# Second FFN matmul reworked: both experts' W2 streamed per hidden half, bias added last, and the PSUM output columns and table transpose moved to match

A Trainium2 kernel in raw Bass, reviewed for correctness before it was run.

## The reference

~~~python
import numpy as np
import jax
import jax.numpy as jnp
def _softmax(x, axis=-1):
    return jax.nn.softmax(x, axis=axis)
def _gelu(x):
    return jax.nn.gelu(x, approximate=True)
def _silu(x):
    return jax.nn.silu(x)
def _sigmoid(x):
    return jax.nn.sigmoid(x)
def _layernorm(x, axis=-1, eps=1e-05):
    m = jnp.mean(x, axis=axis, keepdims=True)
    v = jnp.var(x, axis=axis, keepdims=True)
    return (x - m) / jnp.sqrt(v + eps)
def _scatter_add(tgt, idx, src, axis=0):
    return tgt.at[idx].add(src)
def _segment_sum(src, seg, n):
    return jax.ops.segment_sum(src, seg, n)
kernel_name = 'mk_metaformer_d1_conv_nhwc256_r4_10b186'
def setup_inputs(seed: int=0):
    np.random.seed(seed)
    _w = jnp.asarray
    def _rec_inputs():
        import jax
        import jax.numpy as jnp
        _gk = jax.random.key(seed)
        x = -0.000125 + 0.9999 * jax.random.normal(jax.random.fold_in(_gk, 1), (32, 16, 16, 64), jnp.float32)
        return x
    x = _rec_inputs()
    def _L0_conv_setup():
        import jax, jax.numpy as jnp
        import numpy as np
        from jax import lax
        HEADS, DK, DV, WSZ = (8, 32, 32, 8)
        SCALE = DK ** (-0.5)
        def _conv(t, w):
            return lax.conv_general_dilated(t, w, (1, 1), 'SAME', dimension_numbers=('NHWC', 'HWIO', 'NHWC'))
        key = jax.random.key(seed)
        ks = jax.random.split(key, 8)
        B, H, W, C = (32, 16, 16, 64)
        s1 = 1.0 / np.sqrt(C)
        s3 = 1.0 / np.sqrt(9 * C)
        return {'x': jax.random.normal(ks[0], (B, H, W, C), jnp.float32), 'w_q': jax.random.normal(ks[1], (1, 1, C, DK * HEADS), jnp.float32) * s1, 'w_k': jax.random.normal(ks[2], (1, 1, C, DK * HEADS), jnp.float32) * s1, 'w_v': jax.random.normal(ks[3], (1, 1, C, DV * HEADS), jnp.float32) * s1, 'w_local': jax.random.normal(ks[4], (3, 3, DV * HEADS, DV * HEADS), jnp.float32) * s3, 'b_local': jnp.zeros((DV * HEADS,), jnp.float32), 'w_out': jax.random.normal(ks[5], (1, 1, DV * HEADS, C), jnp.float32) * s1, 'b_out': jnp.zeros((C,), jnp.float32)}
    _L0_conv_all = _L0_conv_setup()
    _L0_conv_in = {k: v for k, v in _L0_conv_all.items() if k in ('w_q', 'w_k', 'w_v', 'w_local', 'b_local', 'w_out', 'b_out')}
    del _L0_conv_all
    def _L0_ffn_setup():
        import jax, jax.numpy as jnp
        import numpy as np
        TOP_K = 2
        key = jax.random.key(seed)
        ks = jax.random.split(key, 4)
        B, L, D, H, E = (8, 1024, 64, 256, 8)
        s = 0.02
        return {'x': jax.random.normal(ks[0], (B, L, D), jnp.float32), 'Wg': jax.random.normal(ks[1], (D, E), jnp.float32) * s, 'bg': jnp.zeros((E,), jnp.float32), 'W1': jax.random.normal(ks[2], (E, D, H), jnp.float32) * s, 'b1': jnp.zeros((E, H), jnp.float32), 'W2': jax.random.normal(ks[3], (E, H, D), jnp.float32) * s, 'b2': jnp.zeros((E, D), jnp.float32)}
    _L0_ffn_all = _L0_ffn_setup()
    _L0_ffn_in = {k: v for k, v in _L0_ffn_all.items() if k in ('Wg', 'bg', 'W1', 'b1', 'W2', 'b2')}
    del _L0_ffn_all
    return {'x': x, 'L0_conv_w_q': _L0_conv_in['w_q'], 'L0_conv_w_k': _L0_conv_in['w_k'], 'L0_conv_w_v': _L0_conv_in['w_v'], 'L0_conv_w_local': _L0_conv_in['w_local'], 'L0_conv_b_local': _L0_conv_in['b_local'], 'L0_conv_w_out': _L0_conv_in['w_out'], 'L0_conv_b_out': _L0_conv_in['b_out'], 'L0_ffn_Wg': _L0_ffn_in['Wg'], 'L0_ffn_bg': _L0_ffn_in['bg'], 'L0_ffn_W1': _L0_ffn_in['W1'], 'L0_ffn_b1': _L0_ffn_in['b1'], 'L0_ffn_W2': _L0_ffn_in['W2'], 'L0_ffn_b2': _L0_ffn_in['b2']}
def reference(x, L0_conv_w_q, L0_conv_w_k, L0_conv_w_v, L0_conv_w_local, L0_conv_b_local, L0_conv_w_out, L0_conv_b_out, L0_ffn_Wg, L0_ffn_bg, L0_ffn_W1, L0_ffn_b1, L0_ffn_W2, L0_ffn_b2):
    import jax
    import jax.numpy as jnp
    def _L0_conv_ref(x, w_q, w_k, w_v, w_local, b_local, w_out, b_out):
        import jax, jax.numpy as jnp
        import numpy as np
        from jax import lax
        HEADS, DK, DV, WSZ = (8, 32, 32, 8)
        SCALE = DK ** (-0.5)
        def _conv(t, w):
            return lax.conv_general_dilated(t, w, (1, 1), 'SAME', dimension_numbers=('NHWC', 'HWIO', 'NHWC'))
        B, H, W, C = x.shape
        nx, ny = (H // WSZ, W // WSZ)
        q = _conv(x, w_q)
        k = _conv(x, w_k)
        v = _conv(x, w_v)
        local_out = _conv(v, w_local) + b_local
        def to_windows(t, d):
            t = t.reshape(B, nx, WSZ, ny, WSZ, HEADS, d)
            return t.transpose(0, 1, 3, 5, 2, 4, 6).reshape(B * nx * ny, HEADS, WSZ * WSZ, d)
        qw, kw, vw = (to_windows(q, DK), to_windows(k, DK), to_windows(v, DV))
        dots = jnp.einsum('bhid,bhjd->bhij', qw, kw) * SCALE
        attn = jax.nn.softmax(dots, axis=-1)
        out = jnp.einsum('bhij,bhjd->bhid', attn, vw)
        out = out.reshape(B, nx, ny, HEADS, WSZ, WSZ, DV)
        out = out.transpose(0, 1, 4, 2, 5, 3, 6).reshape(B, H, W, HEADS * DV)
        out = out + local_out
        out = _conv(out, w_out) + b_out
        return out
    def _L0_ffn_ref(x, Wg, bg, W1, b1, W2, b2):
        import jax, jax.numpy as jnp
        import numpy as np
        TOP_K = 2
        B, L, D = x.shape
        E = W1.shape[0]
        xf = x.reshape(-1, D)
        gate_logits = xf @ Wg + bg
        top_w, top_i = jax.lax.top_k(gate_logits, TOP_K)
        top_w = jax.nn.softmax(top_w, axis=-1)
        w_dense = jnp.sum(jax.nn.one_hot(top_i, E, dtype=xf.dtype) * top_w[..., None], axis=1)
        out = jnp.zeros_like(xf)
        for e in range(E):
            h = jax.nn.gelu(xf @ W1[e] + b1[e], approximate=False)
            out = out + w_dense[:, e:e + 1] * (h @ W2[e] + b2[e])
        return out.reshape(B, L, D)
    def _gn(v, G=32, eps=1e-05):
        B_, H_, W_, C_ = v.shape
        g = v.reshape(B_, H_, W_, G, C_ // G)
        m = jnp.mean(g, axis=(1, 2, 4), keepdims=True)
        s = jnp.var(g, axis=(1, 2, 4), keepdims=True)
        return ((g - m) / jnp.sqrt(s + eps)).reshape(v.shape)
    def _ln_c(v, eps=1e-06):
        m = jnp.mean(v, axis=-1, keepdims=True)
        s = jnp.var(v, axis=-1, keepdims=True)
        return (v - m) / jnp.sqrt(s + eps)
    def _ln_t(v, eps=1e-05):
        m = jnp.mean(v, axis=-1, keepdims=True)
        s = jnp.var(v, axis=-1, keepdims=True)
        return (v - m) / jnp.sqrt(s + eps)
    def _to_tokens(v):
        B_, H_, W_, C_ = v.shape
        return v.reshape(B_, H_ * W_, C_)
    def _from_tokens(t, like):
        return t.reshape(like.shape)
    x = x + _L0_conv_ref(_ln_c(x), L0_conv_w_q, L0_conv_w_k, L0_conv_w_v, L0_conv_w_local, L0_conv_b_local, L0_conv_w_out, L0_conv_b_out)
    t = _to_tokens(x)
    t = t + _L0_ffn_ref(_ln_t(t), L0_ffn_Wg, L0_ffn_bg, L0_ffn_W1, L0_ffn_b1, L0_ffn_W2, L0_ffn_b2)
    x = _from_tokens(t, x)
    return x
_drawn_inputs = setup_inputs
def setup_inputs(seed=0):
    import zlib
    import numpy as np
    out = dict(_drawn_inputs(seed))
    spreads = {'L0_conv_b_local': (0.0, 0.1),
     'L0_conv_b_out': (0.0, 0.34),
     'L0_ffn_bg': (0.0, 0.654),
     'L0_ffn_b1': (0.0, 0.8),
     'L0_ffn_b2': (0.0, 0.492)}
    factors = {'L0_ffn_Wg': 3.725, 'L0_ffn_W1': 8.0, 'L0_ffn_W2': 8.0}
    for name, (base, spread) in spreads.items():
        noise = np.random.default_rng([zlib.crc32(name.encode()), seed]).standard_normal(out[name].shape)
        drawn = base * np.exp(spread * noise) if base else spread * noise
        out[name] = jnp.asarray(drawn.astype(out[name].dtype))
    for name, factor in factors.items():
        out[name] = (out[name] * factor).astype(out[name].dtype)
    return out
~~~

## The kernel before

This version passed the check below.

Parts that the change does not touch are left out, as marked.

~~~python
import itertools
import numpy as np
import concourse.bass as bass
from concourse import mybir
from contextlib import ExitStack
F32 = mybir.dt.float32
F16 = mybir.dt.float16
U32 = mybir.dt.uint32
ACT = mybir.ActivationFunctionType
ALU = mybir.AluOpType
AX = mybir.AxisListType
B, HI, WI, C = 32, 16, 16, 64
HEADS, DK, WSZ = 8, 32, 8
HC = HEADS * DK
E, HID = 8, 256
P = 128
WT = WSZ * WSZ
NT = B * HI * WI // P
TG = 4
NG = NT // TG
GT = TG * P
IG = GT // (HI * WI)
PAIRS = HEADS // 2
TAPS = 9
PADW = WI + 4
PADH = HI + 2
KH = HID // P
BT = 2 * TG
CLS = E * (E - 1) // 2
CAP = NT * P
DYN = NT - 1
BLOCKS = CLS + DYN
NOROW = NT * P
ROW = 2 * C + 4
# ... lines 35 to 37 left out
REC = R_B2 + C // 2
SLOTS = 22
REACH = 6
LANES = 16
GANG = 4
EPS_C, EPS_T = 1e-6, 1e-5
SCALE = DK ** -0.5
XS = 16.0
WS = 16.0
# ... lines 47 to 58 left out
def wait(eng, sem, value):
    if value > 0:
        eng.wait_ge(sem, value)
def steps(body, first, last):
    for s in range(first, last + 1):
        body(s)
TP = (TAPS + 1) // 2
QT = NT // 4
LOADS = (0, QT // 2, QT, 2 * QT, 3 * QT, NT)
LAST = NG + 3
BATCH = [(2 * b, 2) for b in range(NG // 2)]
NB = len(BATCH)
LATE = NG // 2 - 3
SHARED = NG // 2 - 2
def stats_slot(b):
    return 4 * (BATCH[b][0] + BATCH[b][1] + 1) + 2
STEADY = dict(norm=(1, 2, 3), halves=(4, 5, 6, 7), low=(6, 8), turned=9, xs=10, gate=10, gate_out=11, logits=11, top=(12, 12),
              index=(13, 13), classes=(13, 14), tanh=15, ranks=15, ranks_out=15, weights=16, place=17,
              send=(18, 19, 20, 21, 22, 23, 24, 25))
PLANS = {b: STEADY for b in range(3)}
# ... lines 79 to 92 left out
EARLY = 5
FIRST = TG * (BATCH[EARLY][0] + BATCH[EARLY][1]) - CLS
REST = DYN - FIRST
HEAD = 7
TABLE = FIRST + 5
# ... lines 98 to 103 left out
PAIR_OF = list(itertools.combinations(range(E), 2))
# ... lines 105 to 108 left out
def program(nc, x, w_q, w_k, w_v, w_local, b_local, w_out, b_out, wg, bg, w1, b2, w2b1, cst, cst16, rows_hbm, out):
    ctx = ExitStack()
    with ctx:
        def sb(name, shape, dt=F32):
            return ctx.enter_context(nc.sbuf_tensor(name, shape, dt))
        def sem(name):
            return ctx.enter_context(nc.semaphore(name))
# ... lines 116 to 210 left out
        x1 = rowb[:, :, C:2 * C]
        def records(flat, first, count):
            return [flat[:, first + k * 2 * REC:first + (k + 1) * 2 * REC].rearrange("p (x r) -> p x r", x=2) for k in range(count)]
        zf = zs[:].rearrange("p b t a c -> p (b t a c)")
# ... lines 215 to 225 left out
        RING = len(wcur)
        SENT_FROM = RING - 10
        banks = [ctx.enter_context(nc.psum_tensor(f"bank{i}", [P, 512], F32)) for i in range(8)]
# ... lines 229 to 352 left out
        vltb = [banks[3], banks[4], banks[3]]
        def half(bank):
            return bank[:, 0:256].bitcast(F16)
        def weights_of(j):
            if full_of(j) is None:
                lo, hi = PAIR_OF[j - FIRST]
# ... lines 359 to 366 left out
        def _(sp):
# ... lines 368 to 383 left out
            for h in range(2):
                sp.dma_start(wg_sb[h * C:(h + 1) * C, :], wg).then_inc(ffn_in, 16)
            sp.dma_start(wrec[:, :, R_W2:R_B2], w2b1).then_inc(ffn_in, 16)
            sp.wait_ge(cv_ready, 2)
            sp.dma_start(cv[C:P], cv[0:C]).then_inc(cv_in, 16)
# ... lines 389 to 393 left out
            for j in range(BLOCKS):
                d, k = full_of(j), j - FIRST
                if j == 0:
                    sp.wait_ge(table_ready, 1)
                    sp.wait_ge(sent[0], 16 * (FIRST + CLS))
                if k == 0:
                    sp.wait_ge(last_ready, 1)
                    sp.wait_ge(sent[1], 16 * (NT - FIRST - CLS))
                if d == FIRST:
                    sp.wait_ge(table_ready, 2)
# ... lines 404 to 408 left out
                if j >= SLOTS:
                    i = j - SLOTS
                    sp.wait_ge(stored[i % LANES], 16 * (i // LANES + 1))
                start = starts[(d if d is not None and d < FIRST else k if d is None else d - FIRST) % GANG]
                sp.dma_start(xr[:, j % SLOTS], rows_hbm[bass.ds(start, P), :]).then_inc(row_in[j % SLOTS], 16)
        @block.gpsimd
        def _(pool):
            nc.gpsimd.memset(ident[:], 0.0).then_inc(pool_step, 1)
            nc.gpsimd.memset(ones32[:], 1.0).then_inc(ident_ready, 1)
            pool.wait_ge(pool_step, 1)
            nc.gpsimd.affine_select(out=ident[:], in_=ident[:], compare_op=ALU.not_equal, fill=1.0, base=0,
                                    pattern=[[-1, P]], channel_multiplier=1).then_inc(ident_ready, 1)
            pool.wait_ge(ident_ready, 2)
            nc.gpsimd.tensor_copy(ident16[:], ident[:]).then_inc(ident_ready, 1)
            for w in range(2):
                pool.wait_ge(ident_ready, 3 + w)
# ... lines 425 to 466 left out
            def linked():
                pool.wait_ge(ln2_step, pool_n[0])
            def token_norm(b, part):
                n = TG * BATCH[b][1]
                lo, hi = tiles_of(b)[0], tiles_of(b)[-1] + 1
# ... lines 472 to 510 left out
            def send(b, k):
# ... lines 512 to 518 left out
                nc.gpsimd.indirect_dma_start(out=rows_hbm, out_offset=bass.IndirectOffsetOnAxis(ap=posu[:, t:t + 1], axis=0),
                                             in_=rowb[:, t], in_offset=None, bounds_check=CLS * CAP - 1,
                                             oob_is_err=False).then_inc(sent[int(b > EARLY)], 16)
            def body(g):
                nn = sh(g, 2)
# ... lines 524 to 549 left out
            for j in range(BLOCKS):
# ... lines 551 to 557 left out
                nc.gpsimd.indirect_dma_start(out=out, out_offset=bass.IndirectOffsetOnAxis(ap=idx_j, axis=0),
                                             in_=ob[:, j % LANES], in_offset=None, bounds_check=NT * P - 1,
                                             oob_is_err=False).then_inc(stored[j % LANES], 16)
            for k in range(LANES):
                pool.wait_ge(stored[k], 16 * len(range(k, BLOCKS, LANES)))
        @block.scalar
        def _(act):
            act.dma_start(wo_h[:], w_out[0, 0].rearrange("(h d) o -> d h o", d=DK)).then_inc(wout_in, 16)
            act.dma_start(wo_sb[:], w_out[0, 0].rearrange("(k i) o -> i k o", i=P)).then_inc(wout_in, 16)
            act.dma_start(cst_sb[:], cst).then_inc(cst_in, 16)
            act.dma_start(seq16[:], cst16).then_inc(cst_in, 16)
            act.wait_ge(wT_done, 1)
            nc.scalar.copy(wqT[:], banks[0][0:DK, :].rearrange("p (h c) -> p h c", h=HEADS)
                           .unsqueeze(2).broadcast_to([DK, HEADS, 2, C])).then_inc(qk_ready, 1)
            act.wait_ge(wT_done, 2)
            nc.scalar.copy(wvTh[:], banks[2][0:DK, :].rearrange("p (h c) -> p h c", h=HEADS)).then_inc(v_ready, 1)
            nc.scalar.copy(wvT[:], banks[3][:, 0:2 * C].rearrange("p (k c) -> p k c", k=2)).then_inc(v_ready, 1)
            act.wait_ge(sq_in, 1)
            nc.scalar.sqrt(vb[:, 0:QT // 2], va[:, 0:QT // 2]).then_inc(sq_done, 1)
# ... lines 577 to 589 left out
            def second_xs(b):
                n = TG * BATCH[b][1]
                wait(act, xt2_done, b + 1)
                wait(act, gate_done, b)
                nc.scalar.copy(xs2[:, 0:n * P], rt_bank(b)[:].bitcast(F16)[:, 0:n * P]).then_inc(xs2_ready, 1)
            def gate_out(b):
                n = TG * BATCH[b][1]
# ... lines 597 to 609 left out
            def conv_weights_out(u):
# ... lines 611 to 624 left out
                if u == 3:
                    act.wait_ge(cw_done, 1)
                    nc.scalar.mul(cv32[:, 8 * C:], banks[3][0:C, 0:C], WS).then_inc(cw_ready, 1)
                    act.wait_ge(cw_done, 2)
                    nc.scalar.mul(cv32[:, 0:8 * C], banks[4][0:C, :], WS).then_inc(cw_ready, 1)
            def body(g):
                nxt = sh(g, 1)
                for u in range(TG):
# ... lines 633 to 683 left out
                    if is_step(g, 3):
# ... lines 685 to 687 left out
                        if u == 3:
                            nc.scalar.copy(rec16[:, :, 2 * R_B2:2 * REC], b2s).then_inc(w1_high, 1)
                    prv = sh(g, -1)
                    if u == TG - 1 and real(prv):
# ... lines 692 to 725 left out
            for j in range(BLOCKS):
                wait(act, ffn2_done, j - 1)
                for q in range(4):
# ... lines 729 to 732 left out
                    nc.scalar.activation(hh[:, j % 2, q], hidb[j % 2][x][:, k * P:(k + 1) * P], ACT.Gelu, scale=1.0 / (XS * WS),
                                         bias=weights_of(j)[:, x, R_B1 + k:R_B1 + k + 1]).then_inc(gelu_ready, 1)
        @block.vector
        def _(dve):
# ... lines 737 to 780 left out
            dve.wait_ge(wT_done, 1)
            nc.vector.tensor_copy(wkT[:], banks[1][0:DK, :].rearrange("p (h c) -> p h c", h=HEADS)).then_inc(qk_ready, 1)
            statistics(0, QT // 2)
            dve.wait_ge(stats1_ready, QT // 2)
# ... lines 785 to 809 left out
            def top_index(b, k):
# ... lines 811 to 813 left out
                rstep(ins)
            def classes(b, part):
                n = TG * BATCH[b][1]
                one, two = (first2[:, k, 0:n] for k in range(2))
# ... lines 818 to 848 left out
            def positions(b):
# ... lines 850 to 859 left out
                nc.vector.tensor_copy(posu[:, tiles], pos[:, 0:n]).then_inc(pos_ready, 1)
            def token_norm(b, part):
                n = TG * BATCH[b][1]
                lo, hi = tiles_of(b)[0], tiles_of(b)[-1] + 1
                me, qe, mo, qo = (st[:, lo:hi, k] for k in (1, 2, 4, 5))
                m, a, v, r = (vs[:, k, 0:n] for k in range(4))
                if part == 0:
                    wait(dve, stats2_ready, groups(b)[-1] + 1)
                    rstep(nc.vector.tensor_tensor(a, me, mo, ALU.subtract))
# ... lines 869 to 873 left out
                    nc.vector.tensor_tensor(v, v, a, ALU.add).then_inc(power_in, 1)
                if part == 1:
                    wait(dve, power_out, b - SHARED + 1)
                    wait(dve, ln2_ready, b)
# ... lines 878 to 899 left out
            def last_blocks():
                dve.wait_ge(route_step, rn[0])
                nc.vector.scalar_tensor_tensor(lastu[:], cnt[0:1], float(-P), base[0:1], ALU.add, ALU.max).then_inc(last_ready, 1)
            def full_blocks(part):
                count_full(part)
                scan_full(full[:])
                pick_class()
                place_blocks()
                split_full(part)
            def count_full(part):
                rstep(nc.vector.tensor_copy(tbl[:, 0:2], cst_sb[:, 2:4]))
                rlink(nc.vector.tensor_tensor(tbl[:, 3], cnt[:], base, ALU.subtract))
                rlink(nc.vector.tensor_scalar(tblu[:, 0], tbl[:, 3], float(P - 1), float(P), ALU.add, ALU.max))
                rlink(nc.vector.tensor_scalar(tblu[:, 1], tblu[:, 0], 7, None, ALU.logical_shift_right))
                rlink(nc.vector.tensor_scalar(full[:], tblu[:, 1], 1.0, None, ALU.subtract))
                if part == 0:
                    rstep(nc.vector.memset(tbl[:, 2], 0.0))
                else:
                    rstep(nc.vector.tensor_copy(tbl[:, 2], took[:]))
                    rlink(nc.vector.tensor_tensor(tbl[:, 8], full[:], took[:], ALU.subtract))
            def scan_full(f):
                rlink(nc.vector.tensor_tensor_scan(tbl[:, 4], ones32[:], f, 0.0, ALU.mult, ALU.add))
                rlink(nc.vector.tensor_scalar(tbl[:, 5], tbl[:, 4], jcol, None, ALU.is_le))
                rstep(nc.vector.reduce_sum(tcol[:, 0:1], tbl[:, 5], axis=AX.X))
                rlink(nc.vector.tensor_tensor(tbl[:, 6], tbl[:, 5], f, ALU.mult))
                rstep(nc.vector.reduce_sum(tcol[:, 1:2], tbl[:, 6], axis=AX.X))
            def pick_class():
                rlink(nc.vector.tensor_scalar(tbl[:, 7], k0, tcol[:, 0:1], None, ALU.is_equal))
                rlink(nc.vector.tensor_tensor(tbl[:, 5:8], tbl[:, 0:3], tbl[:, 7:8].broadcast_to([P, 3, CLS]), ALU.mult))
                rstep(nc.vector.reduce_sum(tb[:, 0:3], tbl[:, 5:8], axis=AX.X))
            def place_blocks():
                rlink(nc.vector.tensor_tensor(tcol[:, 2:3], jcol, tcol[:, 1:2], ALU.subtract))
                rstep(nc.vector.tensor_tensor(tcol[:, 2:3], tcol[:, 2:3], tb[:, 2:3], ALU.add))
                rlink(nc.vector.tensor_scalar(tcol[:, 3:4], tcol[:, 0:1], float(CLS), float(P), ALU.is_lt, ALU.mult))
                rlink(nc.vector.tensor_tensor(tcol[:, 3:4], tcol[:, 3:4], tcol[:, 2:3], ALU.mult))
                rlink(nc.vector.scalar_tensor_tensor(tb[:, 2:3], tcol[:, 0:1], float(CAP), tcol[:, 3:4], ALU.mult, ALU.add))
                nc.vector.memset(tb[:, 3:4], 0.0).then_inc(tb_ready, 1)
            def split_full(part):
                if part == 0:
                    rlink(nc.vector.tensor_tensor(took[:], full[:], tbl[:, 4], ALU.subtract))
                    rlink(nc.vector.tensor_scalar(took[:], took[:], float(FIRST), 0.0, ALU.add, ALU.max))
                    rlink(nc.vector.tensor_tensor(took[:], took[:], full[:], ALU.min))
                else:
                    rstep(nc.vector.tensor_scalar(tbl[:, 4], full[:], float(P), float(P), ALU.mult, ALU.add))
                    rlink(nc.vector.tensor_scalar(tbl[:, 5], full[:], 0.0, None, ALU.is_gt))
                    rlink(nc.vector.tensor_tensor(tbl[:, 4], tbl[:, 4], tbl[:, 3], ALU.subtract))
                    rlink(nc.vector.tensor_tensor(tbl[:, 4], tbl[:, 4], tbl[:, 5], ALU.mult))
                    rlink(nc.vector.tensor_scalar(past[:], tbl[:, 4], jcol, float(NOROW), ALU.is_gt, ALU.mult))
            def read_table(part):
                if part == 0:
                    dve.wait_ge(tb_done, 1)
                bank, first, n = (banks[5], 0, FIRST) if part == 0 else (outb[1], 2 * P, REST)
                nc.vector.tensor_copy(tbu[:, part * FIRST:part * FIRST + n], bank[0:3, first:first + n]).then_inc(table_ready, 1)
                dve.wait_ge(table_ready, part + 1)
            experts = [None, None]
            def take_weights(d, x):
                if x == 0:
                    since = d - FIRST if d >= FIRST else d
                    if since % GANG == 0:
                        end = min(d + GANG, FIRST if d < FIRST else DYN)
                        experts[0], experts[1] = (values_of(dve, tbu[k:k + 1, d:end], E - 1) for k in range(2))
                    if d >= RING:
                        dve.wait_ge(ffn2_done, block_of(d - RING) + 1)
                    if d == SENT_FROM:
                        dve.wait_ge(sent[0], 16 * (FIRST + CLS))
                        dve.wait_ge(sent[1], 16 * (NT - FIRST - CLS))
                since = d - FIRST if d >= FIRST else d
                ins = nc.vector.tensor_copy(wcur[d % RING][:, x:x + 1], wrec[:, bass.ds(experts[x][since % GANG], 1)])
                if x == 1:
                    ins.then_inc(wcur_ready, 1)
            def body(g):
                nxt, prv2, nn = sh(g, 1), sh(g, -2), sh(g, 2)
                if is_step(g, -1):
                    split_g()
                    dve.wait_ge(wvo_done, 1)
                    nc.vector.tensor_scalar(wvo[:], banks[0][:, 0:PAIRS * C].rearrange("p (a c) -> p a c", a=PAIRS),
                                            WS, None, ALU.mult).then_inc(wvo_ready, 1)
                if is_step(g, 3):
                    dve.wait_ge(ffn_in, 16 * 4)
                    link(nc.vector.tensor_scalar(wg_sb[:], wg_sb[:], WS, None, ALU.mult))
                    link(nc.vector.tensor_copy(wg_hl[:, 0], wg_sb[:]))
                    nc.vector.tensor_tensor(wg_hl[:, 1], wg_sb[:], wg_hl[:, 0], ALU.subtract).then_inc(gatew_ready, 1)
                    nc.vector.memset(oh[:, BT], 0.0).then_inc(gatew_ready, 1)
                for u in range(TG):
                    t, v = tile(g, u)
                    if real(t):
                        src = dots[v % 2][:].rearrange("p (h j) -> p h j", h=HEADS)
                        wait(dve, dots_done, at(t, TG, v + 1))
                        nc.vector.tensor_reduce(mx[:, v % 2], src, axis=AX.X, op=ALU.max).then_inc(mx_ready, 1)
                        wait(dve, mx_ready, at(t, TG, v + 1))
                        wait(dve, exp_ready, at(t, TG, v - 1))
# ... lines 991 to 1022 left out
                    if is_step(g, 0) and u == 0:
                        link(nc.vector.memset(ybias[:], 0.0))
                        dve.wait_ge(ybias_done, 1)
                        dve.wait_ge(cols_ready, 1)
                        nc.vector.tensor_tensor(ybias[0:C, :], banks[1][0:C, 256:257], cols[0:C, 2:3], ALU.add).then_inc(ybias_ready, 1)
                    if u == 0 and real(g):
                        wait(dve, z_done, at(g, TG, -TG))
# ... lines 1030 to 1036 left out
                    if is_step(g, -1) and u == 3:
                        dve.wait_ge(cols_done, 1)
                        nc.vector.tensor_copy(cols[:], banks[1][:, 0:3]).then_inc(cols_ready, 1)
                    if is_step(g, 0) and u == 3:
                        dve.wait_ge(cw_ready, 2)
# ... lines 1042 to 1045 left out
                    if is_step(g, 3):
# ... lines 1047 to 1049 left out
                        if u == 3:
                            dve.wait_ge(w1_high, 5)
                            low = rec16[32:C, :, 2 * R_B2:2 * REC]
                            nc.vector.tensor_tensor(low, b2s[32:C], low, ALU.subtract).then_inc(w1_ready, 1)
                    if is_step(g, -1) and u == 1:
# ... lines 1055 to 1072 left out
                                plain_halves(b, k)
                            for k in parts(b, "low", g, u):
                                low_half(groups(b)[k])
                        for k in parts(b, "logits", g, u):
                            gate_logits(b)
                        for k in parts(b, "top", g, u):
                            top_two(b, k)
                        for k in parts(b, "index", g, u):
                            top_index(b, k)
                        for k in parts(b, "classes", g, u):
                            classes(b, k)
                        for k in parts(b, "weights", g, u):
                            weights(b)
                            if b == SHARED:
                                dve.wait_ge(att_done, NG)
                                dve.wait_ge(w1_ready, TG + 1)
                            if b >= SHARED:
                                for d in range(2 * (b - SHARED), 2 * (b - SHARED) + 2):
                                    take_weights(d, 0)
                                    take_weights(d, 1)
                        for k in parts(b, "place", g, u):
                            positions(b)
                        if b == SHARED + 1 and parts(b, "norm", g, u) == [0]:
                            full_blocks(0)
                        if b == SHARED and parts(b, "logits", g, u):
                            read_table(0)
                    if u == 3 and real(nn) and g < 0:
                        normalise(nn, x_sb, 0)
                    if is_step(g, -1) and u == 3:
                        rsqrt(2, QT // 2, QT)
            steps(body, -2, LAST)
            last_blocks()
            def combine(j):
                row = xr[:, j % SLOTS]
                wait(dve, ffn2_done, j + 1)
                wait(dve, stored[j % LANES], 16 * (j // LANES))
                nc.vector.scalar_tensor_tensor(ob[:, j % LANES], outb[j % 2][:, 0:C], row[:, 2 * C:2 * C + 1], row[:, C:2 * C],
                                               ALU.mult, ALU.add).then_inc(comb_step, 1)
                dve.wait_ge(comb_step, j + 1)
                nc.vector.scalar_tensor_tensor(ob[:, j % LANES], outb[j % 2][:, C:2 * C], row[:, 2 * C + 1:2 * C + 2], ob[:, j % LANES],
                                               ALU.mult, ALU.add).then_inc(comb_ready, 1)
            def mask(k):
                j = FIRST + k
                dve.wait_ge(row_in[j % SLOTS], 16 * (j // SLOTS + 1))
                nc.vector.scalar_tensor_tensor(oidx[:, k:k + 1], xr[:, j % SLOTS, 2 * C + 2:2 * C + 3].bitcast(U32), 2 * NOROW - 1,
                                               past[:, k:k + 1], ALU.bitwise_and, ALU.bitwise_or).then_inc(masked, 1)
            taken = 8
            while taken < 2 * HEAD:
                take_weights(taken // 2, taken % 2)
                taken += 1
            for j in range(BLOCKS):
                combine(j)
                if j == FIRST - 8:
                    count_full(1)
                if j == FIRST - 4:
                    split_full(1)
                    dve.wait_ge(route_step, rn[0])
                if j == TABLE - 4:
                    scan_full(tbl[:, 8])
                if j == TABLE - 3:
                    pick_class()
                if j == TABLE - 2:
                    place_blocks()
                if j == TABLE:
                    read_table(1)
                if full_of(j) is None:
                    mask(j - FIRST)
                ahead = min(2 * (j + 1 + HEAD), 2 * FIRST) if j < TABLE else 2 * FIRST + (j - TABLE + 1) * 7 // 4
                while taken < 2 * DYN and taken < ahead:
                    take_weights(taken // 2, taken % 2)
                    taken += 1
        @block.tensor
        def _(pe):
            pe.wait_ge(ident_ready, 2)
            pe.wait_ge(wqk_in, 32)
            for bank, w in ((banks[0], wq_sb), (banks[1], wk_sb), (banks[2], wv_sb)):
                if w is wv_sb:
                    pe.wait_ge(wv_in, 16)
                for h in range(HEADS):
                    last = nc.tensor.transpose(bank[0:DK, h * C:(h + 1) * C], w[:, h * DK:(h + 1) * DK], ident[0:C, 0:C])
                if w is wk_sb:
                    last.then_inc(wT_done, 1)
            for k in range(2):
                last = nc.tensor.transpose(banks[3][:, k * C:(k + 1) * C], wv_sb[:, k * P:(k + 1) * P], ident[0:C, 0:C])
            last.then_inc(wT_done, 1)
            pe.wait_ge(qk_ready, 2)
            for h in range(HEADS):
                last = nc.tensor.matmul(banks[4][:, h * C:(h + 1) * C], wqT[:, h].rearrange("p a c -> p (a c)"), wkT[:, h],
                                        start=True, stop=True)
            last.then_inc(g_done, 1)
            pe.wait_ge(v_ready, 2)
            pe.wait_ge(ident_ready, 7)
            pe.wait_ge(wout_in, 32)
            for h in range(HEADS):
                o = (h % 2) * C
                last = nc.tensor.matmul(banks[0][o:o + C, (h // 2) * C:(h // 2 + 1) * C], wvTh[:, h], wo_h[:, h],
                                        start=True, stop=True)
            last.then_inc(wvo_done, 1)
            def conv_weights(u):
# ... lines 1172 to 1184 left out
                for j in range(3):
                    if (j == 0 and u == 1) or (j > 0 and u == 2):
# ... lines 1187 to 1189 left out
                        for m in range(2 * j, min(2 * j + 2, TP)):
                            n = P if m < TP - 1 else C
                            for k in range(2):
                                o = (m % 2) * 2 * P + k * n
                                last = nc.tensor.transpose(vltb[j][:, o:o + n], vl[0:n, m, k * P:(k + 1) * P], ident[0:n, 0:n])
                        last.then_inc(vlT_done, 1)
                if u == 3:
                    pe.wait_ge(vlT_ready, 3)
                    for k in [TAPS - 1] + list(range(TAPS - 1)):
                        for oc in range(2):
                            last = nc.tensor.matmul(banks[4 if k < 8 else 3][0:C, (k % 8) * C:(k % 8 + 1) * C],
                                                    vlT[:, k // 2, oc, (k % 2) * C:(k % 2 + 1) * C], wo_sb[:, oc],
                                                    start=(oc == 0), stop=(oc == 1))
# ... lines 1203 to 1205 left out
            def do_a(nxt, pr):
                b = nxt % 2
                bank = turn[a_turn[pr]]
                rhs = xsp[:, b, :, 1:1 + HI, 2:2 + WI]
                for hv, wsp in enumerate((g_hi, g_lo)):
                    last = nc.tensor.matmul(bank[:], wsp[:, pr * P:(pr + 1) * P], rhs, start=(hv == 0), stop=(hv == 1))
                last.then_inc(a_done, 1)
            def window_read(g):
# ... lines 1214 to 1232 left out
            def gate_logits(b, g, u):
                n = TG * BATCH[b][1]
                wait(pe, xs2_ready, b + 1)
                if b < LATE and real(sh(g, -2)):
                    wait(pe, x1_ready, at(sh(g, -2), 2, 2 if u == 3 else 0))
                if b == 0:
                    pe.wait_ge(gatew_ready, 2)
# ... lines 1240 to 1256 left out
            def body(g):
                nxt, prv, prv2 = sh(g, 1), sh(g, -1), sh(g, -2)
                for u in range(TG):
# ... lines 1260 to 1302 left out
                    if u == 2:
# ... lines 1304 to 1312 left out
                        if real(prv2):
                            if real(nxt):
                                wait(pe, bd_ready, at(nxt, 2, 2))
                            else:
                                wait(pe, bd_ready, 2 * NG)
                                wait(pe, x1_ready, at(prv2, 2, 0))
                            window_read(g)
                            wait(pe, y_ready, at(prv2, 1, 1))
                            for k in range(TG):
                                last = nc.tensor.transpose(turn[YT][:, k * P:(k + 1) * P], ys[:, prv2 % 2, k * P:(k + 1) * P], ident[:])
                            last.then_inc(yt_done, 1)
                            if is_step(prv2, NG - 1):
# ... lines 1325 to 1327 left out
                    if u == 3:
# ... lines 1329 to 1333 left out
                        if real(prv):
                            wait(pe, z_ready, at(prv, TG, TG))
                            for k in range(2):
                                for hf in range(2):
                                    pr = 2 * hf + k
                                    last = nc.tensor.matmul(attb[hf * C:(hf + 1) * C, :], wvo[:, pr], zs[:, prv % 2, :, pr, :],
                                                            start=False, stop=(k == 1), skip_group_check=True)
                            last.then_inc(att_done, 1)
                    if is_step(g, -1) and u == 3:
                        pe.wait_ge(rows_in, 16 * 3)
                        nc.tensor.transpose(banks[1][:, 0:3], rows[:], ident[0:3, 0:3]).then_inc(cols_done, 1)
                    if is_step(g, 0):
                        if u == 0:
                            pe.wait_ge(cols_ready, 1)
                            for k in range(2):
                                last = nc.tensor.matmul(banks[1][0:C, 256:257], wo_sb[:, k], cols[:, k:k + 1],
                                                        start=(k == 0), stop=(k == 1))
                            last.then_inc(ybias_done, 1)
                        conv_weights(u)
                    t, v = tile(g, u - 2)
                    if real(t):
                        wait(pe, pn_ready, at(t, TG, v + 1))
                        wait(pe, pt_ready, at(t, TG, v))
                        for pr in range(PAIRS):
                            last = nc.tensor.transpose(ptb[:, pr * P:(pr + 1) * P], pn[:, v % 2, pr * P:(pr + 1) * P], ident[:])
                        last.then_inc(pt_done, 1)
                    t, v = tile(g, u - 3)
                    if real(t):
# ... lines 1362 to 1366 left out
                        for w in range(2):
                            last = nc.tensor.matmul(zo[:, :, :, w, :], bt[:, t % 2, 2 * v + w],
                                                    pt[:, v % 2, :, w * WT:(w + 1) * WT], start=True, stop=True)
                        last.then_inc(z_done, 1)
                    if u == 1 and real(nxt):
# ... lines 1372 to 1375 left out
                        nc.tensor.matmul(turn[XT][:], both16[:].rearrange("p k c -> p (k c)"), xsp[:, nb, :, 1:1 + HI, 2:2 + WI],
                                         start=True, stop=True).then_inc(xt_done, 1)
                    for b, k in due("turned", g, u):
                        second_xt(b, g)
                        if b == SHARED + 1:
                            hold(8)
                    for b, k in due("gate", g, u):
                        gate_logits(b, g, u)
                        if b == SHARED:
                            hold(4)
                            pe.wait_ge(tb_ready, 1)
                            nc.tensor.transpose(banks[5][0:3, 0:FIRST], tb[0:FIRST, 0:3], ident[0:FIRST, 0:FIRST]).then_inc(tb_done, 1)
                            hold(24)
                        if b == SHARED + 1:
                            hold(24)
                    for b, k in due("ranks", g, u):
                        if b > 3:
                            ranks(b, g)
            steps(body, -1, LAST)
            pe.wait_ge(rank_ready, NB)
            def rows_t(j):
                wait(pe, row_in[j % SLOTS], 16 * (j // SLOTS + 1))
                wait(pe, xt3_ready, j - 1)
                nc.tensor.transpose(half(xtb[j % 2])[:, 0:P], xr[:, j % SLOTS, 0:C].bitcast(F16), ident16[:]).then_inc(xt3_done, 1)
            def ffn1(j):
                wait(pe, xt3_ready, j + 1)
                if full_of(j) is not None:
                    pe.wait_ge(wcur_ready, full_of(j) + 1)
                if j == 0:
                    pe.wait_ge(table_ready, 1)
                wait(pe, gelu_ready, 4 * (j - 1))
                for q in range(4):
                    x, k = q // 2, q % 2
                    for h in range(2):
                        w1c = weights_of(j)[:, x, 0:R_W2].bitcast(F16)[:, h * HID + k * P:h * HID + (k + 1) * P]
                        last = nc.tensor.matmul(hidb[j % 2][x][:, k * P:(k + 1) * P], w1c, xtt[:, j % 3], start=(h == 0), stop=(h == 1))
                    if k == 1:
                        last.then_inc(hid_done, 1)
            def ffn2(j):
                wait(pe, comb_ready, j - 1)
                if j == TABLE + 2:
                    pe.wait_ge(table_ready, 2)
                o = outb[j % 2][:, 0:2 * C]
                nc.tensor.matmul(o, seq16[:, 1], weights_of(j)[:, :, R_B2:REC].bitcast(F16), start=True, stop=False, skip_group_check=True)
                for q in range(4):
                    x, k = q // 2, q % 2
                    wait(pe, gelu_ready, 4 * j + q + 1)
                    last = nc.tensor.matmul(o[:, x * C:(x + 1) * C], hh[:, j % 2, q], weights_of(j)[:, x, R_W2 + k * C:R_W2 + (k + 1) * C],
                                            start=False, stop=(k == 1), skip_group_check=True)
                if j == TABLE:
                    pe.wait_ge(tb_ready, 2)
                    last = nc.tensor.transpose(outb[1][0:3, 2 * P:2 * P + REST], tb[0:REST, 0:3], ident[0:REST, 0:REST])
                last.then_inc(ffn2_done, 1)
            rows_t(0)
            rows_t(1)
            for j in range(BLOCKS + 1):
                if j < BLOCKS:
                    ffn1(j)
                if j + 2 < BLOCKS:
                    rows_t(j + 2)
                if j > 0:
                    ffn2(j - 1)
_INS = ['x', 'L0_conv_w_q', 'L0_conv_w_k', 'L0_conv_w_v', 'L0_conv_w_local', 'L0_conv_b_local', 'L0_conv_w_out',
        'L0_conv_b_out', 'L0_ffn_Wg', 'L0_ffn_bg', 'L0_ffn_W1']
def kernel(**inputs):
    import concourse.bacc as bacc
    from concourse.bass_utils import run_bass_kernel_spmd
    nc = bacc.Bacc("TRN2", target_bir_lowering=False, num_devices=1)
    laid = {name: np.ascontiguousarray(inputs[name]) for name in _INS}
    laid['x'] = laid['x'].reshape(B * HI * WI, C)
    b2 = np.zeros((P, E, C), np.float32)
    b2[0] = b2[32] = inputs['L0_ffn_b2']
    laid['b2'] = b2
    laid['w2b1'] = np.concatenate([np.asarray(inputs['L0_ffn_W2']).reshape(E, KH, P, C).transpose(2, 0, 1, 3).reshape(P, E, KH * C),
                                   np.asarray(inputs['L0_ffn_b1']).reshape(E, KH, P).transpose(2, 0, 1)], axis=2)
    lo, hi = np.triu_indices(E, 1)
    cst = np.zeros((P, 6, CLS), np.float32)
    cst[:, 0] = np.arange(1, CLS + 1)
    cst[:, 1] = np.arange(CLS) * CAP
    cst[:, 2], cst[:, 3] = lo, hi
    cst[:, 4] = np.arange(P)[:, None]
    cst[:, 5] = np.arange(CLS)
    laid['cst'] = cst
    laid['cst16'] = np.stack([np.triu(np.ones((P, P)), 1), np.ones((P, P))], axis=1).astype(np.float16)
    arrays, args = {}, []
    for name, a in laid.items():
        a = np.ascontiguousarray(a)
        arrays[f"in_{name}"] = a
        args.append(nc.dram_tensor(f"in_{name}", a.shape, mybir.dt.from_np(a.dtype), kind="ExternalInput").ap())
    args.append(nc.dram_tensor("rows_hbm", ((CLS + 1) * CAP, ROW), F32, kind="Internal").ap())
    args.append(nc.dram_tensor("out", (B * HI * WI, C), F32, kind="ExternalOutput").ap())
# ... lines 1467 to 1470 left out
~~~

## The change

Each of the four hidden halves is multiplied by the W2 columns of both selected experts in one 128-column matmul, so the output tile becomes four 64-column blocks. Blocks 0 and 3 are the wanted products: the low expert's hidden by its own W2, and the high expert's by its own. The bias matmul moves from the front of the chain to the end and writes just those two blocks through a stepped view. `combine` and the second table read are shifted to the new columns.

~~~diff
--- before.py
+++ after.py
@@ -947,9 +947,9 @@
                     rlink(nc.vector.tensor_scalar(past[:], tbl[:, 4], jcol, float(NOROW), ALU.is_gt, ALU.mult))
             def read_table(part):
                 if part == 0:
                     dve.wait_ge(tb_done, 1)
-                bank, first, n = (banks[5], 0, FIRST) if part == 0 else (outb[1], 2 * P, REST)
+                bank, first, n = (banks[5], 0, FIRST) if part == 0 else (outb[1], 3 * P, REST)
                 nc.vector.tensor_copy(tbu[:, part * FIRST:part * FIRST + n], bank[0:3, first:first + n]).then_inc(table_ready, 1)
                 dve.wait_ge(table_ready, part + 1)
             experts = [None, None]
             def take_weights(d, x):
@@ -1108,9 +1108,9 @@
                 wait(dve, stored[j % LANES], 16 * (j // LANES))
                 nc.vector.scalar_tensor_tensor(ob[:, j % LANES], outb[j % 2][:, 0:C], row[:, 2 * C:2 * C + 1], row[:, C:2 * C],
                                                ALU.mult, ALU.add).then_inc(comb_step, 1)
                 dve.wait_ge(comb_step, j + 1)
-                nc.vector.scalar_tensor_tensor(ob[:, j % LANES], outb[j % 2][:, C:2 * C], row[:, 2 * C + 1:2 * C + 2], ob[:, j % LANES],
+                nc.vector.scalar_tensor_tensor(ob[:, j % LANES], outb[j % 2][:, 3 * C:4 * C], row[:, 2 * C + 1:2 * C + 2], ob[:, j % LANES],
                                                ALU.mult, ALU.add).then_inc(comb_ready, 1)
             def mask(k):
                 j = FIRST + k
                 dve.wait_ge(row_in[j % SLOTS], 16 * (j // SLOTS + 1))
@@ -1414,18 +1414,19 @@
             def ffn2(j):
                 wait(pe, comb_ready, j - 1)
                 if j == TABLE + 2:
                     pe.wait_ge(table_ready, 2)
-                o = outb[j % 2][:, 0:2 * C]
-                nc.tensor.matmul(o, seq16[:, 1], weights_of(j)[:, :, R_B2:REC].bitcast(F16), start=True, stop=False, skip_group_check=True)
+                o = outb[j % 2][:, 0:4 * C]
                 for q in range(4):
                     x, k = q // 2, q % 2
                     wait(pe, gelu_ready, 4 * j + q + 1)
-                    last = nc.tensor.matmul(o[:, x * C:(x + 1) * C], hh[:, j % 2, q], weights_of(j)[:, x, R_W2 + k * C:R_W2 + (k + 1) * C],
-                                            start=False, stop=(k == 1), skip_group_check=True)
+                    nc.tensor.matmul(o[:, 2 * x * C:2 * (x + 1) * C], hh[:, j % 2, q], weights_of(j)[:, :, R_W2 + k * C:R_W2 + (k + 1) * C],
+                                     start=(k == 0), stop=False, skip_group_check=True)
+                last = nc.tensor.matmul(o.rearrange("p (a c) -> p a c", a=4)[:, 0:4:3], seq16[:, 1], weights_of(j)[:, :, R_B2:REC].bitcast(F16),
+                                        start=False, stop=True, skip_group_check=True)
                 if j == TABLE:
                     pe.wait_ge(tb_ready, 2)
-                    last = nc.tensor.transpose(outb[1][0:3, 2 * P:2 * P + REST], tb[0:REST, 0:3], ident[0:REST, 0:REST])
+                    last = nc.tensor.transpose(outb[1][0:3, 3 * P:3 * P + REST], tb[0:REST, 0:3], ident[0:REST, 0:REST])
                 last.then_inc(ffn2_done, 1)
             rows_t(0)
             rows_t(1)
             for j in range(BLOCKS + 1):
~~~

## The check

The check is the build for the chip, then a run in the instruction-level simulator with its race detector on. The run must end, and the outputs must be finite and agree with the reference within bounds. The ways it can end:

A. it passes
B. a data race: two accesses to the same memory (SBUF, PSUM or DRAM) that nothing orders, a PSUM bank conflict among them
C. a semaphore race: a wait that different increments can meet, or an increment or clear that is not ordered with a wait and can change what the wait sees
D. deadlock or hang: instructions wait on each other for ever, whether the build finds the cycle, the simulator stops, or the run times out
E. NaN or inf turns up in an output or on the way
F. wrong values: finite, but they differ from the reference by more than the check allows
G. a read of memory that was never written or still holds another tile's data, or an access out of bounds
H. the build refuses the kernel: no space, an operand or instruction that the hardware rules do not allow, or a check of the builder such as low-precision accumulation
I. the chip stops the program with an error

## The review, before the run

**PSUM accumulation in `ffn2` (most risk).** All five matmuls of a block write one bank, `outb[j % 2]`, on all four quadrants. The old code set `start=True` once, on the bias matmul over all 128 columns, and ran everything else with `start=False`. The new code has `start=(k == 0)`, so two starts fall in the same bank. The Trainium skill's PSUM page says that a starting matmul clears the written bits, not the data, over the whole 2 KiB bank for the quadrants it writes. A later non-starting matmul overwrites wherever the bit is clear.

Trace of one block, with C = 64:
- q=0 (x=0, k=0), start: bank bits cleared, columns 0:128 written, bits 0:128 set.
- q=1 (x=0, k=1): adds into 0:128. Block 0 now holds the full h0·W2_lo.
- q=2 (x=1, k=0), start: clears the bits of the whole bank, 0:128 included, then writes 128:256 and sets those bits. The data in 0:128 stays but its bits are clear.
- q=3: adds into 128:256. Block 3 (192:256) is h1·W2_hi.
- bias, `start=False`, on `[:, 0:4:3]`, columns 0:64 and 192:256. Block 3 has its bits set, so the bias is added. Block 0 has its bits clear, so the bias **overwrites** the finished product.

After this, `outb[j % 2][:, 0:C]` holds only the low expert's b2. `combine` multiplies it by the low expert's weight and adds it to the row. Every token loses its low-index expert's h·W2 term, in all 91 blocks (28 + 63). W2 is scaled by 8 and each product sums 256 hidden units, so the loss is far above rounding. The values stay finite. `skip_group_check=True` on these matmuls keeps the group check from objecting to the two interleaved groups.

Had the bias stayed first, or had q=2 not started, the chain would hold. With a single start at q=0, q=2 would find clear bits at 128:256 and overwrite them correctly.

**Block selection.** The rhs is `weights_of(j)[:, :, R_W2 + k * C:...]`, shape [P, 2, 64]. For x=0 the wanted product is the first 64 columns. For x=1 it is the second 64 of 128:256, that is 192:256. `combine` reads `3 * C:4 * C`, so this is consistent.

**Shapes.** `0:4:3` selects indices 0 and 3, giving an output of [P, 2, 64] against a bias rhs of [P, 2, 64] f16. The output stays inside one bank. Stepped matmul outputs are already used for `zo`.

**Table transpose.** FIRST = 4·12 − 28 = 20, REST = 43, TABLE = 25 (odd, so `outb[1]`). The new columns 384:427 are clear of 0:256 and within 512. `read_table(1)` uses the same `3 * P`. The transpose follows the bias matmul in PE order, and the next use of that bank waits on `table_ready` 2 at TABLE + 2.

**Bank reuse.** `wait(pe, comb_ready, j - 1)` keeps `ffn2(j)` behind `combine(j-2)`, the last reader of this bank. `combine` waits `ffn2_done` ≥ j + 1, which the last instruction of the block increments. The order is unchanged.

**Semaphore counts.** There is one `ffn2_done` per block. The `gelu_ready` waits stay at 4j + q + 1, and the bias now follows the last of them. No increment was lost when `last` moved.

**Weight lifetime.** `wcur` slots are reused only after `ffn2_done`, which now follows the bias read. Safe.

**Uninitialised data.** Blocks 1 and 2 are written and never read. No NaN source is added, because the overwrite stores finite bias sums.

The place that deserves the least trust is the pair `start=(k == 0)` and the closing bias matmul with `start=False`.

Chances: A 8%, B 2%, C 1%, D 1%, E 1%, F 83%, G 1%, H 3%, I 0%.

Forecast: F

## The result

The version gave wrong values.

~~~text
output 0 (32, 16, 16, 64): relative error 2.710e-01 (under 2e-2 is asked for); farthest at (9, 11, 3, 48): 5.584024429321289 for 13.623781204223633
~~~

## The repair

A later version passed the same check. Against the failing version:

~~~diff
--- before.py
+++ after.py
@@ -1414,19 +1414,19 @@
             def ffn2(j):
                 wait(pe, comb_ready, j - 1)
                 if j == TABLE + 2:
                     pe.wait_ge(table_ready, 2)
                 o = outb[j % 2][:, 0:4 * C]
                 for q in range(4):
                     x, k = q // 2, q % 2
                     wait(pe, gelu_ready, 4 * j + q + 1)
                     nc.tensor.matmul(o[:, 2 * x * C:2 * (x + 1) * C], hh[:, j % 2, q], weights_of(j)[:, :, R_W2 + k * C:R_W2 + (k + 1) * C],
-                                     start=(k == 0), stop=False, skip_group_check=True)
+                                     start=(q == 0), stop=False, skip_group_check=True)
                 last = nc.tensor.matmul(o.rearrange("p (a c) -> p a c", a=4)[:, 0:4:3], seq16[:, 1], weights_of(j)[:, :, R_B2:REC].bitcast(F16),
                                         start=False, stop=True, skip_group_check=True)
                 if j == TABLE:
                     pe.wait_ge(tb_ready, 2)
                     last = nc.tensor.transpose(outb[1][0:3, 3 * P:3 * P + REST], tb[0:REST, 0:3], ident[0:REST, 0:REST])
                 last.then_inc(ffn2_done, 1)
             rows_t(0)
             rows_t(1)
             for j in range(BLOCKS + 1):
~~~

## Why

**The fault.** In `ffn2` the four product matmuls of a block carry `start=(k == 0)`. With `x, k = q // 2, q % 2`, that is true at q=0 and again at q=2. Both write `o = outb[j % 2][:, 0:4 * C]`, one bank on all 128 partitions. The closing bias matmul on `[:, 0:4:3]` carries `start=False`, so it relies on finding its columns marked as written.

By the Trainium skill's page "PSUM — Partial Sum Buffer", a starting matmul clears the written bits over its whole 2 KiB bank in the quadrants it writes. It leaves the data alone. A matmul without start adds where the bit is set and overwrites where it is clear.

With C = 64, one block goes as follows:

- q=0, start: bits of the bank cleared; columns 0:128 written and marked.
- q=1: adds to 0:128. Block 0 (0:64) is the complete product of the first expert.
- q=2, start: bits of the bank cleared again, including those of 0:128, whose data stays; columns 128:256 written and marked.
- q=3: adds to 128:256. Block 3 (192:256) is the complete product of the second expert.
- bias, no start: block 3 is marked, so the bias is added. Block 0 is not marked, so the bias replaces the product.

`combine` then reads `outb[j % 2][:, 0:C]` and weights a value that is only the first expert's `b2`. Every block runs this sequence, so every token loses one expert's h·W2 term. All stored values are finite.

**The message.** The tool reports `relative error 2.710e-01 (under 2e-2 is asked for)`. Its farthest element is 5.584024429321289 against 13.623781204223633, short by about 8.04. A missing weighted product fits: W2 is drawn with factor 8 and each product sums 256 hidden units. The size of the term at that element was not computed here.

**The repair.** Its single line changes `start=(k == 0)` to `start=(q == 0)`. q=0 still clears the whole bank, so marks left by the bank's previous block cannot leak in. q=2 now finds the bits of 128:256 clear and overwrites without starting. q=1 and q=3 add as before. Bits of 0:128 survive to the bias, which adds in both block 0 and block 3. This cures the arithmetic; it does not merely quiet the check.

The rest of the original change stays in the passing version: the wider rhs `weights_of(j)[:, :, ...]`, the stepped bias output, the read at `3 * C:4 * C`, and the table moved to `3 * P`. None of these lines had to change for the check to pass.

`skip_group_check=True` stands on every one of these matmuls in both versions. By its name it turns off a check on groups. Whether that check would have refused the two starts was not run.

**Not settled.** No run isolates the error per expert or shows block 0 holding only the bias. That step comes from the documented bit rule, and the one-token repair bears it out.

## On a chip

The fault would do the same harm on a chip: the first expert's product would be replaced by its bias, with no error raised. This rests on the skill's PSUM page, which reports on trn2 that a second start in the same bank and quadrant makes the first group's next non-starting matmul overwrite its partial sum silently; this kernel was not run on a chip.

## The review in hindsight

The review named both the cause and the right letter. The deciding step was the trace at q=2: "clears the bits of the whole bank, 0:128 included", followed by the bias meeting clear bits in block 0 and set bits in block 3. That yields a wrong first expert and a right second one, with finite values.

One sentence is wrong: "Had the bias stayed first, or had q=2 not started, the chain would hold." The second half matches the repair. The first does not follow. With the bias first and `start=(k == 0)` kept, q=0 would clear the bits and overwrite the bias in block 0. q=2 would do the same to the bias in block 3, so both biases would be lost. A bias placed first worked in the version before the change, where it carried the sole start and every product had `start=False`.

## What to carry to other kernels

When several accumulation chains share one PSUM bank and quadrant, count the matmuls that start. A second start clears the marks of the first chain's finished columns, so the next non-starting matmul there overwrites instead of adding. Moving an accumulating term such as a bias from the front of a chain to its end changes which start it depends on. Where such chains are open at once, put one start on the first matmul issued in that bank and quadrant, keep the chains on disjoint columns, and follow the bits of each column range up to the last write.
